# A change to a kernel

A Trainium2 kernel in Tile for eight cores. Each change is traced through the code before it is run; then its result is given, and at the end why.

## The inputs

From the reference program:

~~~python
kernel_name = 'mk_recurrent_d1_jaxref_r8_89405d'
_drawn_inputs = setup_float32
def setup_float32(seed: int=0):
    np.random.seed(seed)
    _w = jnp.asarray
    def _L0_attn_setup():
        import jax, jax.numpy as jnp
        import numpy as np
        D = 128
        H = 16
        DH = D // H
        key = jax.random.key(0)
        ks = jax.random.split(key, 7)
        s = 0.02
        return {'z': jax.random.normal(ks[0], (8, 128, D), dtype=jnp.float32), 'ln_w': jnp.ones((D,), dtype=jnp.float32), 'ln_b': jnp.zeros((D,), dtype=jnp.float32), 'W_qkv': jax.random.normal(ks[1], (D, 3 * D), dtype=jnp.float32) * s, 'b_qkv': jnp.zeros((3 * D,), dtype=jnp.float32), 'W_proj': jax.random.normal(ks[2], (D, D), dtype=jnp.float32) * s, 'b_proj': jnp.zeros((D,), dtype=jnp.float32)}
    _L0_attn_in = _L0_attn_setup()
    def _L0_ffn_setup():
        import jax, jax.numpy as jnp
        import numpy as np
        from jax import lax
        D = 128
        H = 512
        E = 8
        TOPK = 2
        key = jax.random.key(0)
        ks = jax.random.split(key, 7)
        s = 0.02
        return {'x': jax.random.normal(ks[0], (2, 256, D), dtype=jnp.float32), 'W1': jax.random.normal(ks[1], (E, D, H), dtype=jnp.float32) * s, 'b1': jnp.zeros((E, H), dtype=jnp.float32), 'W2': jax.random.normal(ks[2], (E, H, D), dtype=jnp.float32) * s, 'b2': jnp.zeros((E, D), dtype=jnp.float32), 'Wr': jax.random.normal(ks[3], (D, E), dtype=jnp.float32) * s, 'br': jnp.zeros((E,), dtype=jnp.float32)}
    _L0_ffn_in = _L0_ffn_setup()
    _d = {'L0_attn_z': _L0_attn_in['z'], 'L0_attn_ln_w': _L0_attn_in['ln_w'], 'L0_attn_ln_b': _L0_attn_in['ln_b'], 'L0_attn_W_qkv': _L0_attn_in['W_qkv'], 'L0_attn_b_qkv': _L0_attn_in['b_qkv'], 'L0_attn_W_proj': _L0_attn_in['W_proj'], 'L0_attn_b_proj': _L0_attn_in['b_proj'], 'L0_ffn_W1': _L0_ffn_in['W1'], 'L0_ffn_b1': _L0_ffn_in['b1'], 'L0_ffn_W2': _L0_ffn_in['W2'], 'L0_ffn_b2': _L0_ffn_in['b2'], 'L0_ffn_Wr': _L0_ffn_in['Wr'], 'L0_ffn_br': _L0_ffn_in['br']}
    _x0 = _d['L0_attn_z']
    _d['L0_attn_z'] = jax.random.normal(jax.random.fold_in(jax.random.key(0), 1), (4, 1024, 128), dtype=_x0.dtype)
    del _x0
    return _d
def setup_float32(seed=0):
    import zlib
    import numpy as np
    out = dict(_drawn_inputs(seed))
    spreads = {'L0_attn_ln_w': (1.0, 0.6),
     'L0_attn_ln_b': (0.0, 0.8),
     'L0_attn_b_qkv': (0.0, 0.8),
     'L0_attn_b_proj': (0.0, 0.8),
     'L0_ffn_b1': (0.0, 0.8),
     'L0_ffn_b2': (0.0, 0.1),
     'L0_ffn_br': (0.0, 0.1)}
    factors = {'L0_attn_W_qkv': 8.0, 'L0_attn_W_proj': 8.0, 'L0_ffn_W1': 2.961, 'L0_ffn_W2': 2.671}
    for name, (base, spread) in spreads.items():
        noise = np.random.default_rng([zlib.crc32(name.encode()), seed]).standard_normal(out[name].shape)
        drawn = base * np.exp(spread * noise) if base else spread * noise
        out[name] = jnp.asarray(drawn.astype(out[name].dtype))
    for name, factor in factors.items():
        out[name] = (out[name] * factor).astype(out[name].dtype)
    return out
def setup_inputs():
    return {k: jnp.asarray(v).astype(jnp.bfloat16) for k, v in setup_float32(0).items()}
~~~

## The kernel

This version passes the check below. Lines that stand in the diff are not repeated here, as marked.

~~~python
# ... lines 1 to 4 stand in the diff
from concourse.libnrt import (
    PhysicalAddress,
    get_dma_mask_from_physical,
    logical_to_physical_core_id,
# ... lines 9 to 15 stand in the diff
AX = mybir.AxisListType
P = 128
D = 128
H = 16
DH = 8
E = 8
HID = 512
EPS = 1e-5
LOG2E = 1.4426950408889634
QSCALE = 128.0 * LOG2E / math.sqrt(DH)
EXP_SCALE = math.log(2.0) / 128.0
DEN_LO = 1e-30
DEN_HI = 1e30
def input_shard_spec():
# ... lines 30 to 54 stand in the diff
    wp = const.tile([P, D], BF16, name="wp")
    wr = const.tile([P, E], BF16, name="wr")
    b1 = const.tile([P, HID], BF16, name="b1")
    b2 = const.tile([E, D], BF16, name="b2")
    lnw = const.tile([P, 1], BF16, name="lnw")
    lnb = const.tile([P, 1], BF16, name="lnb")
    bv = const.tile([P, 1], BF16, name="bv")
# ... lines 62 to 323 stand in the diff
            r = arm.logical % 8
            phys = logical_to_physical_core_id(arm.logical - r, arm.node_id_4, trn_type="TRN2")
            pa = PhysicalAddress.from_phys(phys)
            if r == 0:
                cc.wait_entry_barrier(synchronizes=[every[:]])
                cc.wait_inc(cc.sems[0], 7 * 8, acquire=[every[:]])
            else:
                mask = get_dma_mask_from_physical(arm.pa.phys, phys)
                m8 = 0
                for b in range(16):
                    if mask >> b & 1 and bin(m8).count("1") < 8:
                        m8 |= 1 << b
                cc.remote_dma(every[:, r - 1], mine[:], remote_sem=cc.sems[0], pid=pa.pnc, routing_id=pa.rid,
                              dma_engine_mask=m8)
    ov = out.rearrange("b s d -> (b s) d").rearrange("(r p n) d -> p r n d", r=8, p=P, n=4)
    with tc.If(nc.sync.snap(pid) == 0):
        nc.sync.dma_start(out=ov[:, 0], in_=mine[:])
        nc.sync.dma_start(out=ov[:, 1:8], in_=every[:])
    ctx.close()
~~~

## The check

Each version is built for the chip and then run in the instruction-level simulator with its race detector on. The run must end, and the outputs must be finite and agree with the reference within bounds. A version can fail by a data race, a semaphore race, a deadlock, NaN or inf, wrong values, a read of memory that it has not written, or a refusal by the build. The simulator fills memory that was never written with NaN and refuses most reads of bytes that still belong to an earlier tile. Tile gives a tile its slot at its first write; tiles of one tag take their slots in the order in which the code first writes them, while other ready work may be reordered; a deadlock over slots is found when the kernel is built. The race detector takes semaphore waits and drains, with what follows from them, as order. Queue order serves between TensorE's matmuls and transposes, except in the row-tile case below; on another engine it does not order a compute instruction's write after an earlier compute instruction's read, whatever the distance. It also counts as data races, when nothing orders them, two engines on one PSUM bank and 32-partition quadrant, reads included; two matmuls from different row tiles of one tiling mode into one bank and quadrant; and two Pool instructions in which different Q7 cores both read or both write the same 16 partitions, the cores being counted from each operand's start partition. A wait on an engine's compute instruction covers its earlier compute instructions. Most reads of SBUF or PSUM bytes last written under another tensor's name are refused, padding included.

## Change 1, to the kernel above

~~~diff
--- before.py
+++ after.py
@@ -1,4 +1,5 @@
 import math
+from contextlib import ExitStack
 import concourse.bass as bass
 import concourse.tile as tile
 from concourse import mybir
@@ -9,7 +10,6 @@
 )
 FP32 = mybir.dt.float32
 BF16 = mybir.dt.bfloat16
-I16 = mybir.dt.int16
 I32 = mybir.dt.int32
 ACT = mybir.ActivationFunctionType
 ALU = mybir.AluOpType
@@ -30,25 +30,20 @@
     return {"L0_attn_z": (("core_a", "core_b"), None, None)}
 def kernel(tc, ins, outs):
     nc = tc.nc
-    PE = mybir.EngineType.PE
     out = outs[0]
     z = ins["L0_attn_z"]
     pid = nc.sync.partition_id()
     half = nc.sync.snap(pid % 2)
     off_own = half * 512
     off_oth = 512 - half * 512
-    from contextlib import ExitStack
     ctx = ExitStack()
     const = ctx.enter_context(tc.tile_pool(name="const", bufs=1))
-    work = ctx.enter_context(tc.tile_pool(name="work", bufs=3))
+    work = ctx.enter_context(tc.tile_pool(name="work", bufs=2))
     ptp = ctx.enter_context(tc.tile_pool(name="ptp", bufs=6))
-    htp = ctx.enter_context(tc.tile_pool(name="htp", bufs=4))
+    htp = ctx.enter_context(tc.tile_pool(name="htp", bufs=6))
     psS = ctx.enter_context(tc.tile_pool(name="psS", bufs=3, space=bass.MemoryType.PSUM))
-    psA = ctx.enter_context(tc.tile_pool(name="psA", bufs=1, space=bass.MemoryType.PSUM))
-    psM = ctx.enter_context(tc.tile_pool(name="psM", bufs=1, space=bass.MemoryType.PSUM))
+    psA = ctx.enter_context(tc.tile_pool(name="psA", bufs=2, space=bass.MemoryType.PSUM))
     xall = const.tile([P, 8, D], BF16, name="xall")
-    nc.sync.dma_start(out=xall[:, 0:4, :], in_=z[0, bass.ds(off_own, 512), :].rearrange("(p n) d -> p n d", n=4))
-    nc.sync.dma_start(out=xall[:, 4:8, :], in_=z[0, bass.ds(off_oth, 512), :].rearrange("(p n) d -> p n d", n=4))
     w1 = const.tile([P, E, HID], BF16, name="w1")
     w2 = const.tile([P, E, 4, D], BF16, name="w2")
     wqkv = const.tile([P, 3 * D], BF16, name="wqkv")
@@ -62,262 +57,429 @@
     bqk = const.tile([1, 2 * D], BF16, name="bqk")
     bpb = const.tile([P, D], BF16, name="bpb")
     brb = const.tile([P, E], BF16, name="brb")
-    nc.vector.memset(b1[:], 0.0)
     W1 = ins["L0_ffn_W1"]
     W2 = ins["L0_ffn_W2"]
-    nc.gpsimd.dma_start(out=w1[:, 0:2, :], in_=W1[0:2].rearrange("e d h -> d e h"))
+    row = lambda ap: ap.rearrange("(o c) -> o c", o=1)
+    col = lambda ap: ap.rearrange("(p o) -> p o", o=1)
+    nc.sync.dma_start(out=xall[:, 0:4, :], in_=z[0, bass.ds(off_own, 512), :].rearrange("(p n) d -> p n d", n=4))
+    nc.sync.dma_start(out=xall[:, 4:8, :], in_=z[0, bass.ds(off_oth, 512), :].rearrange("(p n) d -> p n d", n=4))
+    nc.scalar.dma_start(out=w1[:, 0:2, :], in_=W1[0:2].rearrange("e d h -> d e h"))
+    nc.scalar.dma_start(out=lnw[:], in_=col(ins["L0_attn_ln_w"]))
+    nc.scalar.dma_start(out=lnb[:], in_=col(ins["L0_attn_ln_b"]))
     nc.sync.dma_start(out=wqkv[:], in_=ins["L0_attn_W_qkv"][:, :])
-    nc.sync.dma_start(out=b1[0:E, :], in_=ins["L0_ffn_b1"][:, :])
-    nc.scalar.dma_start(out=lnw[:], in_=ins["L0_attn_ln_w"].rearrange("(p o) -> p o", o=1))
-    nc.scalar.dma_start(out=lnb[:], in_=ins["L0_attn_ln_b"].rearrange("(p o) -> p o", o=1))
+    nc.sync.dma_start(out=wr[:], in_=ins["L0_ffn_Wr"][:, :])
+    nc.sync.dma_start(out=brb[:], in_=row(ins["L0_ffn_br"]).broadcast_to([P, E]))
+    nc.sync.dma_start(out=bqk[:], in_=row(ins["L0_attn_b_qkv"][0:2 * D]))
+    nc.sync.dma_start(out=w2[:, 0:4], in_=W2[0:4].rearrange("e (p c) d -> p e c d", c=4))
+    nc.sync.dma_start(out=w1[:, 5:8, :], in_=W1[5:8].rearrange("e d h -> d e h"))
+    nc.sync.dma_start(out=b2[:], in_=ins["L0_ffn_b2"][:, :])
+    nc.sync.dma_start(out=w2[:, 4:8], in_=W2[4:8].rearrange("e (p c) d -> p e c d", c=4))
+    nc.sync.dma_start(out=wp[:], in_=ins["L0_attn_W_proj"][:, :])
+    nc.sync.dma_start(out=bv[:], in_=col(ins["L0_attn_b_qkv"][2 * D:3 * D]))
+    nc.sync.dma_start(out=bpb[:], in_=row(ins["L0_attn_b_proj"]).broadcast_to([P, D]))
+    identf = const.tile([P, 64], FP32, name="identf")
+    ident = identf[:].bitcast(BF16)
+    nc.gpsimd.memset(identf[:], 0.0)
+    nc.gpsimd.affine_select(out=ident, in_=ident, compare_op=ALU.not_equal, fill=1.0,
+                            base=0, pattern=[[-1, P]], channel_multiplier=1)
+    b1f = const.tile([P, HID // 2], FP32, name="b1f")
+    b1 = b1f[:].bitcast(BF16)
+    nc.gpsimd.memset(b1f[:], 0.0)
+    nc.gpsimd.dma_start(out=b1[0:E, :], in_=ins["L0_ffn_b1"][:, :])
     nc.gpsimd.dma_start(out=w1[:, 2:5, :], in_=W1[2:5].rearrange("e d h -> d e h"))
-    nc.gpsimd.dma_start(out=w1[:, 5:8, :], in_=W1[5:8].rearrange("e d h -> d e h"))
-    nc.scalar.dma_start(out=bqk[:], in_=ins["L0_attn_b_qkv"][0:2 * D].rearrange("(o c) -> o c", o=1))
-    nc.sync.dma_start(out=wr[:], in_=ins["L0_ffn_Wr"][:, :])
-    nc.sync.dma_start(out=bv[:], in_=ins["L0_attn_b_qkv"][2 * D:3 * D].rearrange("(p o) -> p o", o=1))
-    nc.sync.dma_start(out=brb[:], in_=ins["L0_ffn_br"].rearrange("(o c) -> o c", o=1).broadcast_to([P, E]))
-    nc.gpsimd.dma_start(out=w2[:, 0:4], in_=W2[0:4].rearrange("e (p c) d -> p e c d", c=4))
-    nc.gpsimd.dma_start(out=w2[:, 4:8], in_=W2[4:8].rearrange("e (p c) d -> p e c d", c=4))
-    nc.sync.dma_start(out=wp[:], in_=ins["L0_attn_W_proj"][:, :])
-    nc.sync.dma_start(out=bpb[:], in_=ins["L0_attn_b_proj"].rearrange("(o c) -> o c", o=1).broadcast_to([P, D]))
-    nc.sync.dma_start(out=b2[:], in_=ins["L0_ffn_b2"][:, :])
-    ident = const.tile([P, P], BF16, name="ident")
-    nc.vector.memset(ident[:], 0.0)
-    nc.gpsimd.affine_select(out=ident[:], in_=ident[:], compare_op=ALU.not_equal, fill=1.0,
-                            base=0, pattern=[[-1, P]], channel_multiplier=1)
-    one = const.tile([1, 1], BF16, name="one")
-    nc.vector.memset(one[:], 1.0)
-    sel = const.tile([P, P], BF16, name="sel")
-    nc.vector.memset(sel[:], 0.0)
-    for j in range(4):
-        nc.vector.memset(sel[32 * j:32 * j + 8, 32 * j + 8:32 * j + 9], -0.5)
-    wqp = const.tile([P, 4, 4, 32], BF16, name="wqp")
-    wkp = const.tile([P, 4, 4, 32], BF16, name="wkp")
+    wqpf = const.tile([P, 256], FP32, name="wqpf")
+    wkpf = const.tile([P, 256], FP32, name="wkpf")
+    nc.gpsimd.memset(wqpf[:], 0.0)
+    nc.gpsimd.memset(wkpf[:], 0.0)
+    wqp = wqpf[:].bitcast(BF16).rearrange("p (g j r) -> p g j r", g=4, j=4)
+    wkp = wkpf[:].bitcast(BF16).rearrange("p (g j r) -> p g j r", g=4, j=4)
     bqp = const.tile([1, 4, 4, 32], BF16, name="bqp")
     bkp = const.tile([1, 4, 4, 32], BF16, name="bkp")
-    nc.gpsimd.memset(wqp[:], 0.0)
-    nc.gpsimd.memset(wkp[:], 0.0)
-    nc.vector.memset(bqp[:], 0.0)
-    nc.vector.memset(bkp[:], 0.0)
-    vaug = const.tile([P, 8, H, 9], BF16, name="vaug")
-    nc.gpsimd.memset(vaug[:], 1.0)
-    epsb = const.tile([P, 1], FP32, name="epsb")
+    nc.gpsimd.memset(bqp[:], 0.0)
+    nc.gpsimd.memset(bkp[:], 0.0)
+    nc.gpsimd.memset(bkp[:, :, :, 8:9], 1.0)
+    one = const.tile([1, 1], BF16, name="one")
+    nc.gpsimd.memset(one[:], 1.0)
+    onesb = const.tile([P, P], BF16, name="onesb")
+    nc.gpsimd.memset(onesb[:], 1.0)
+    nc.gpsimd.tensor_copy(wqp[:, :, :, 0:8], wqkv[:, 0:128].rearrange("p (g j r) -> p g j r", g=4, j=4))
+    nc.gpsimd.tensor_copy(wkp[:, :, :, 0:8], wqkv[:, 128:256].rearrange("p (g j r) -> p g j r", g=4, j=4))
+    nc.gpsimd.tensor_copy(bqp[:, :, :, 0:8], bqk[:, 0:128].rearrange("p (g j r) -> p g j r", g=4, j=4))
+    nc.gpsimd.tensor_copy(bkp[:, :, :, 0:8], bqk[:, 128:256].rearrange("p (g j r) -> p g j r", g=4, j=4))
+    vaugf = const.tile([P, 8 * H * 16], FP32, name="vaugf")
+    vaug = vaugf[:].bitcast(BF16).rearrange("p (c h r) -> p c h r", c=8, h=H)
+    nc.gpsimd.memset(vaugf[:], 0.0)
+    nc.gpsimd.memset(vaug[:, :, :, 8:9], 1.0)
+    self_ = const.tile([P, 64], FP32, name="self_")
+    sel = self_[:].bitcast(BF16)
+    nc.gpsimd.memset(self_[:], 0.0)
+    for j in range(4):
+        nc.gpsimd.memset(sel[32 * j:32 * j + 8, 32 * j + 8:32 * j + 9], -0.5)
+    sel18 = const.tile([P, 2, 9], BF16, name="sel18")
+    idq = ident.rearrange("p (jj ci r) -> p jj ci r", jj=2, ci=2)
+    nc.gpsimd.tensor_add(sel18[:], idq[:, :, 0, 0:9], idq[:, :, 1, 0:9])
+    keep = const.tile([P, 1], FP32, name="keep")
+    nc.gpsimd.memset(keep[:], 1.0)
     xn = const.tile([P, 4, D], BF16, name="xn")
     zp = const.tile([P, 8, D], BF16, name="zp")
     xnT = const.tile([P, 512], BF16, name="xnT")
     xT = const.tile([P, 512], BF16, name="xT")
     znT = const.tile([P, 1024], BF16, name="znT")
     lnw32 = const.tile([P, 2], FP32, name="lnw32")
-    nc.vector.tensor_copy(lnw32[:, 0:1], lnw[:])
-    nc.vector.tensor_copy(lnw32[:, 1:2], lnb[:])
-    mean_o = None
-    rst_o = None
-    for hf in range(2):
+    rst = const.tile([P, 2, 8], FP32, name="rst")
+    mean = const.tile([P, 8], FP32, name="mean")
+    def ln_stats(hf):
         bn = work.tile([P, 4, 6], FP32, name="bn", tag="bn")
         for n in range(4):
             nc.vector.bn_stats(out=bn[:, n, :], in_=xall[:, hf * 4 + n, :])
-        mean = const.tile([P, 4], FP32, name=f"mean{hf}")
+        m = mean[:, hf * 4:hf * 4 + 4]
         dif = work.tile([P, 4], FP32, name="dif", tag="dif")
         m2 = work.tile([P, 4], FP32, name="m2", tag="m2")
         var = work.tile([P, 4], FP32, name="var", tag="var")
-        nc.vector.tensor_add(mean[:], bn[:, :, 1], bn[:, :, 4])
+        vv = work.tile([P, 2, 4], FP32, name="vv", tag="vv")
         nc.vector.tensor_sub(dif[:], bn[:, :, 1], bn[:, :, 4])
-        nc.vector.tensor_scalar(out=mean[:], in0=mean[:], scalar1=0.5, scalar2=None, op0=ALU.mult)
         nc.vector.tensor_add(m2[:], bn[:, :, 2], bn[:, :, 5])
         nc.vector.scalar_tensor_tensor(out=dif[:], in0=dif[:], scalar=0.25, in1=dif[:], op0=ALU.mult, op1=ALU.mult)
         nc.vector.scalar_tensor_tensor(out=var[:], in0=m2[:], scalar=1.0 / D, in1=dif[:], op0=ALU.mult, op1=ALU.add)
-        vv = work.tile([P, 2, 4], FP32, name="vv", tag="vv")
         nc.vector.tensor_scalar(out=vv[:, 0, :], in0=var[:], scalar1=EPS, scalar2=None, op0=ALU.add)
-        nc.vector.tensor_scalar(out=vv[:, 1, :], in0=var[:], scalar1=1.0 + EPS, scalar2=EPS * EPS, op0=ALU.mult, op1=ALU.add)
+        nc.vector.tensor_scalar(out=vv[:, 1, :], in0=var[:], scalar1=1.0 + EPS, scalar2=EPS * EPS, op0=ALU.mult,
+                                op1=ALU.add)
         sq = work.tile([P, 2, 4], FP32, name="sq", tag="sq")
         nc.scalar.activation(sq[:], vv[:], ACT.Sqrt)
-        rst = const.tile([P, 2, 4], FP32, name=f"rst{hf}")
-        nc.vector.reciprocal(rst[:], sq[:])
-        if hf == 0:
-            mean_o, rst_o = mean, rst
-            for n in range(4):
-                nc.vector.tensor_scalar(out=xn[:, n, :], in0=xall[:, n, :], scalar1=mean[:, n:n + 1],
-                                        scalar2=rst[:, 0, n:n + 1], op0=ALU.subtract, op1=ALU.mult)
-        for n in range(4):
-            nc.vector.tensor_scalar(out=zp[:, hf * 4 + n, :], in0=xall[:, hf * 4 + n, :], scalar1=mean[:, n:n + 1],
-                                    scalar2=rst[:, 1, n:n + 1], op0=ALU.subtract, op1=ALU.mult)
-        if hf == 0:
-            tp = psM.tile([P, 512], BF16, name="tp", tag="m")
-            for n in range(4):
-                nc.tensor.transpose(tp[:, n * P:(n + 1) * P], xn[:, n, :], ident[:])
-            nc.vector.tensor_copy(xnT[:], tp[:])
-        tp = psM.tile([P, 512], BF16, name="tp", tag="m")
-        for n in range(4):
-            nc.tensor.transpose(tp[:, n * P:(n + 1) * P], zp[:, hf * 4 + n, :], ident[:])
+        nc.vector.tensor_add(m, bn[:, :, 1], bn[:, :, 4])
+        nc.vector.tensor_scalar(out=m, in0=m, scalar1=0.5, scalar2=None, op0=ALU.mult)
+        return sq
+    def ln_recip(hf, sq):
+        nc.vector.reciprocal(rst[:, :, hf * 4:hf * 4 + 4], sq[:])
+    def apply(dst, i, n):
+        nc.vector.tensor_scalar(out=dst[:, n, :], in0=xall[:, n, :], scalar1=mean[:, n:n + 1],
+                                scalar2=rst[:, i, n:n + 1], op0=ALU.subtract, op1=ALU.mult)
+    def transpose4(src, n0):
+        tp = psA.tile([P, 512], BF16, name="tp", tag="av")
+        for n in range(4):
+            nc.tensor.transpose(tp[:, n * P:(n + 1) * P], src[:, n0 + n, :], ident)
+        return tp
+    sq0 = ln_stats(0)
+    ln_recip(0, sq0)
+    for n in range(4):
+        apply(xn, 0, n)
+    sq1 = ln_stats(1)
+    tp = transpose4(xn, 0)
+    nc.vector.tensor_copy(xnT[:], tp[:])
+    tpx = transpose4(xall, 0)
+    ln_recip(1, sq1)
+    for n in range(4):
+        apply(zp, 1, n)
+    nc.vector.tensor_copy(xT[:], tpx[:])
+    nc.vector.tensor_copy(lnw32[:, 0:1], lnw[:])
+    nc.vector.tensor_copy(lnw32[:, 1:2], lnb[:])
+    bcol = const.tile([P, 8], FP32, name="bcol")
+    swr = const.tile([P, E], FP32, name="swr")
+    lg = const.tile([P, 4, E], FP32, name="lg")
+    wts = const.tile([P, 4, E], FP32, name="wts")
+    wtb = const.tile([P, 4, E], BF16, name="wtb")
+    wT = const.tile([E, 512], BF16, name="wT")
+    yacc = const.tile([P, 4, D], FP32, name="yacc")
+    qp = const.tile([P, 4, 512], BF16, name="qp")
+    kp = const.tile([P, 4, 1024], BF16, name="kp")
+    w1v = w1[:].rearrange("p e (h c) -> p e c h", c=4)
+    b1v = b1.rearrange("p (h c) -> p c h", c=4)
+    def zn_half(hf):
+        tp = transpose4(zp, hf * 4)
         nc.vector.tensor_scalar(out=znT[:, hf * 512:(hf + 1) * 512], in0=tp[:], scalar1=lnw32[:, 0:1],
                                 scalar2=lnw32[:, 1:2], op0=ALU.mult, op1=ALU.add)
-    nc.vector.tensor_copy(wqp[:, :, :, 0:8], wqkv[:, 0:128].rearrange("p (g j r) -> p g j r", g=4, j=4))
-    nc.vector.tensor_copy(wkp[:, :, :, 0:8], wqkv[:, 128:256].rearrange("p (g j r) -> p g j r", g=4, j=4))
-    nc.vector.tensor_copy(bqp[:, :, :, 0:8], bqk[:, 0:128].rearrange("p (g j r) -> p g j r", g=4, j=4))
-    nc.vector.tensor_copy(bkp[:, :, :, 0:8], bqk[:, 128:256].rearrange("p (g j r) -> p g j r", g=4, j=4))
-    nc.vector.memset(bkp[:, :, :, 8:9], 1.0)
-    bcol_ps = psM.tile([P, 8], FP32, name="bcol_ps", tag="m")
-    for i, (bp_) in enumerate((bqp, bkp)):
-        for g in range(4):
-            nc.tensor.matmul(bcol_ps[:, i * 4 + g:i * 4 + g + 1], lhsT=bp_[:, g].rearrange("p j r -> p (j r)"), rhs=one[:],
-                             start=True, stop=True)
-    bcol = const.tile([P, 8], FP32, name="bcol")
-    nc.vector.tensor_copy(bcol[:], bcol_ps[:])
-    tp = psM.tile([P, 512], BF16, name="tp", tag="m")
-    for n in range(4):
-        nc.tensor.transpose(tp[:, n * P:(n + 1) * P], xall[:, n, :], ident[:])
-    nc.vector.tensor_copy(xT[:], tp[:])
-    onesb = const.tile([P, P], BF16, name="onesb")
-    nc.vector.memset(onesb[:], 1.0)
-    rps = psM.tile([P, 5, E], FP32, name="rps", tag="m")
-    for n in range(4):
-        nc.tensor.matmul(rps[:, n, :], lhsT=xT[:, n * P:(n + 1) * P], rhs=wr[:], start=True, stop=True)
-    nc.tensor.matmul(rps[:, 4, :], lhsT=onesb[:], rhs=wr[:], start=True, stop=True)
-    swr = const.tile([P, E], FP32, name="swr")
-    nc.vector.tensor_copy(swr[:], rps[:, 4, :])
-    lg = const.tile([P, 4, E], FP32, name="lg")
-    mt = const.tile([P, 4, E], FP32, name="mt")
-    for n in range(4):
-        nc.vector.tensor_scalar(out=mt[:, n, :], in0=swr[:], scalar1=mean_o[:, n:n + 1], scalar2=None, op0=ALU.mult)
-    nc.vector.tensor_sub(lg[:], rps[:, 0:4, :], mt[:])
-    for n in range(4):
-        nc.vector.scalar_tensor_tensor(out=lg[:, n, :], in0=lg[:, n, :], scalar=rst_o[:, 0, n:n + 1], in1=brb[:],
-                                       op0=ALU.mult, op1=ALU.add)
-    top8 = const.tile([P, 4, 8], FP32, name="top8")
-    for n in range(4):
-        nc.vector.max(out=top8[:, n, :], in_=lg[:, n, :])
-    msk = const.tile([P, 4, E], FP32, name="msk")
-    nc.vector.tensor_tensor(out=msk[:], in0=lg[:], in1=top8[:, :, 1:2].broadcast_to([P, 4, E]), op=ALU.is_ge)
-    nc.vector.tensor_sub(lg[:], lg[:], top8[:, :, 0:1].broadcast_to([P, 4, E]))
-    rex = const.tile([P, 4, E], FP32, name="rex")
-    nc.scalar.activation(rex[:], lg[:], ACT.Exp)
-    nc.vector.tensor_mul(rex[:], rex[:], msk[:])
-    rsum = const.tile([P, 4], FP32, name="rsum")
-    nc.vector.tensor_reduce(out=rsum[:], in_=rex[:], axis=AX.X, op=ALU.add)
-    nc.vector.reciprocal(rsum[:], rsum[:])
-    wts = const.tile([P, 4, E], FP32, name="wts")
-    nc.vector.tensor_mul(wts[:], rex[:], rsum[:].rearrange("p (n o) -> p n o", o=1).broadcast_to([P, 4, E]))
-    wtb = const.tile([P, 4, E], BF16, name="wtb")
-    nc.vector.tensor_copy(wtb[:], wts[:])
-    wT = const.tile([E, 512], BF16, name="wT")
-    tp2 = psM.tile([E, 512], BF16, name="tp2", tag="m")
-    for n in range(4):
-        nc.tensor.transpose(tp2[:, n * P:(n + 1) * P], wtb[:, n, :], ident[:])
-    nc.vector.tensor_copy(wT[:], tp2[:])
-    yacc = const.tile([P, 4, D], FP32, name="yacc")
-    yps = psM.tile([P, 4, D], FP32, name="yps", tag="m")
-    for n in range(4):
-        nc.tensor.matmul(yps[:, n, :], lhsT=wT[:, n * P:(n + 1) * P], rhs=b2[:], start=(n == 0), stop=True,
-                         skip_group_check=True)
-    nc.vector.tensor_copy(yacc[:], yps[:])
-    w1v = w1[:].rearrange("p e (h c) -> p e c h", c=4)
-    b1v = b1[:].rearrange("p (h c) -> p c h", c=4)
-    for e in range(E):
-        hts = []
-        for cp in range(2):
-            hp = psS.tile([P, 1024], FP32, name="hp", tag="S")
+    def router():
+        rps = psA.tile([P, 5, E], FP32, name="rps", tag="av")
+        for n in range(4):
+            nc.tensor.matmul(rps[:, n, :], lhsT=xT[:, n * P:(n + 1) * P], rhs=wr[:], start=True, stop=True)
+        nc.tensor.matmul(rps[:, 4, :], lhsT=onesb[:], rhs=wr[:], start=True, stop=True)
+        nc.vector.tensor_copy(swr[:], rps[:, 4, :])
+        for n in range(4):
+            nc.vector.tensor_scalar(out=lg[:, n, :], in0=swr[:], scalar1=mean[:, n:n + 1], scalar2=None, op0=ALU.mult)
+        nc.vector.tensor_sub(lg[:], rps[:, 0:4, :], lg[:])
+        for n in range(4):
+            nc.vector.scalar_tensor_tensor(out=lg[:, n, :], in0=lg[:, n, :], scalar=rst[:, 0, n:n + 1], in1=brb[:],
+                                           op0=ALU.mult, op1=ALU.add)
+        top8 = work.tile([P, 4, 8], FP32, name="top8", tag="top8")
+        for n in range(4):
+            nc.vector.max(out=top8[:, n, :], in_=lg[:, n, :])
+        msk = work.tile([P, 4, E], FP32, name="msk", tag="msk")
+        nc.vector.tensor_tensor(out=msk[:], in0=lg[:], in1=top8[:, :, 1:2].broadcast_to([P, 4, E]), op=ALU.is_ge)
+        nc.vector.tensor_sub(lg[:], lg[:], top8[:, :, 0:1].broadcast_to([P, 4, E]))
+        th = work.tile([P, 4, E], FP32, name="th", tag="th")
+        nc.scalar.activation(th[:], lg[:], ACT.Tanh, scale=0.5)
+        dn = work.tile([P, 4, E], FP32, name="dn", tag="dn")
+        nc.vector.tensor_scalar(out=dn[:], in0=th[:], scalar1=-1.0, scalar2=1.0, op0=ALU.mult, op1=ALU.add)
+        nc.vector.reciprocal(dn[:], dn[:])
+        nc.vector.scalar_tensor_tensor(out=lg[:], in0=th[:], scalar=1.0, in1=dn[:], op0=ALU.add, op1=ALU.mult)
+        nc.vector.tensor_mul(lg[:], lg[:], msk[:])
+        rsum = work.tile([P, 4], FP32, name="rsum", tag="rsum")
+        nc.vector.tensor_reduce(out=rsum[:], in_=lg[:], axis=AX.X, op=ALU.add)
+        nc.vector.reciprocal(rsum[:], rsum[:])
+        nc.vector.tensor_mul(wts[:], lg[:], rsum[:].rearrange("p (n o) -> p n o", o=1).broadcast_to([P, 4, E]))
+        nc.vector.tensor_copy(wtb[:], wts[:])
+        tp2 = psA.tile([E, 512], BF16, name="tp2", tag="av")
+        for n in range(4):
+            nc.tensor.transpose(tp2[:, n * P:(n + 1) * P], wtb[:, n, :], ident)
+        nc.vector.tensor_copy(wT[:], tp2[:])
+        yps = psA.tile([P, 4, D], FP32, name="yps", tag="av")
+        for n in range(4):
+            nc.tensor.matmul(yps[:, n, :], lhsT=wT[:, n * P:(n + 1) * P], rhs=b2[:], start=(n == 0), stop=True,
+                             skip_group_check=True)
+        nc.vector.tensor_copy(yacc[:], yps[:])
+    def qk_bias():
+        bcol_ps = psA.tile([P, 8], FP32, name="bcol_ps", tag="av")
+        for i, (bp_) in enumerate((bqp, bkp)):
+            for g in range(4):
+                nc.tensor.matmul(bcol_ps[:, i * 4 + g:i * 4 + g + 1], lhsT=bp_[:, g].rearrange("p j r -> p (j r)"),
+                                 rhs=one[:], start=True, stop=True)
+        nc.vector.tensor_copy(bcol[:], bcol_ps[:])
+    class Gelu:
+        hts = {}
+        def __init__(self, e, cp):
+            self.e, self.cp = e, cp
+        def fill(self):
+            self.ps = psS.tile([P, 1024], FP32, name="hp", tag="S")
             for ci in range(2):
-                c = cp * 2 + ci
-                sl = hp[:, ci * 512:(ci + 1) * 512]
-                nc.tensor.matmul(sl, lhsT=w1v[:, e, c, :], rhs=xnT[:], start=True, stop=False)
-                nc.tensor.matmul(sl, lhsT=b1v[:, c, :], rhs=ident[:, e:e + 1].broadcast_to([P, 512]), start=False, stop=True)
+                c = self.cp * 2 + ci
+                sl = self.ps[:, ci * 512:(ci + 1) * 512]
+                nc.tensor.matmul(sl, lhsT=w1v[:, self.e, c, :], rhs=xnT[:], start=True, stop=False)
+                nc.tensor.matmul(sl, lhsT=b1v[:, c, :], rhs=ident[:, self.e:self.e + 1].broadcast_to([P, 512]),
+                                 start=False, stop=True)
+        def act(self):
             ht = htp.tile([P, 1024], BF16, name="ht", tag="ht")
-            nc.scalar.activation(ht[:], hp[:], ACT.Gelu)
-            hts.append(ht)
-        yps = psM.tile([P, 4, D], FP32, name="yps", tag="m")
-        for n in range(4):
-            for c in range(4):
-                nc.tensor.matmul(yps[:, n, :], lhsT=hts[c // 2][:, (c % 2) * 512 + n * P:(c % 2) * 512 + (n + 1) * P],
-                                 rhs=w2[:, e, c, :], start=(n == 0 and c == 0), stop=(c == 3), skip_group_check=True)
-        for n in range(4):
-            nc.vector.scalar_tensor_tensor(out=yacc[:, n, :], in0=yps[:, n, :], scalar=wts[:, n, e:e + 1],
-                                           in1=yacc[:, n, :], op0=ALU.mult, op1=ALU.add)
-    qp = const.tile([P, 4, 512], BF16, name="qp")
-    kp = const.tile([P, 4, 1024], BF16, name="kp")
-    for g in range(4):
-        ps = psS.tile([P, 1024], FP32, name="kps", tag="S")
-        for i in range(2):
-            nc.tensor.matmul(ps[:, i * 512:(i + 1) * 512], lhsT=wkp[:, g].rearrange("p j r -> p (j r)"),
-                             rhs=znT[:, i * 512:(i + 1) * 512], start=True, stop=True)
-        nc.vector.tensor_scalar(out=kp[:, g, :], in0=ps[:], scalar1=bcol[:, 4 + g:5 + g], scalar2=None, op0=ALU.add)
-        ps = psS.tile([P, 1024], FP32, name="qps", tag="S")
-        nc.tensor.matmul(ps[:, 0:512], lhsT=wqp[:, g].rearrange("p j r -> p (j r)"), rhs=znT[:, 0:512],
-                         start=True, stop=False, skip_group_check=True)
-        qs = work.tile([P, 512], BF16, name="qs", tag="qs")
-        nc.scalar.activation(qs[:], ps[:, 0:512], ACT.Square, bias=bcol[:, g:g + 1])
-        nc.tensor.matmul(ps[:, 0:512], lhsT=sel[:], rhs=qs[:], start=False, stop=True, skip_group_check=True)
-        nc.vector.tensor_scalar(out=qp[:, g, :], in0=ps[:, 0:512], scalar1=bcol[:, g:g + 1], scalar2=QSCALE,
-                                op0=ALU.add, op1=ALU.mult)
-        if g == 0:
+            nc.scalar.activation(ht[:], self.ps[:], ACT.Gelu)
+            Gelu.hts[self.cp] = ht
+        def use(self):
+            if self.cp == 0:
+                return
+            e, hts = self.e, dict(Gelu.hts)
+            yps = psA.tile([P, 4, D], FP32, name="yps", tag="av")
+            for n in range(4):
+                for c in range(4):
+                    nc.tensor.matmul(yps[:, n, :],
+                                     lhsT=hts[c // 2][:, (c % 2) * 512 + n * P:(c % 2) * 512 + (n + 1) * P],
+                                     rhs=w2[:, e, c, :], start=(n == 0 and c == 0), stop=(c == 3),
+                                     skip_group_check=True)
+            for n in range(4):
+                nc.vector.scalar_tensor_tensor(out=yacc[:, n, :], in0=yps[:, n, :], scalar=wts[:, n, e:e + 1],
+                                               in1=yacc[:, n, :], op0=ALU.mult, op1=ALU.add)
+    class KJob:
+        def __init__(self, g):
+            self.g = g
+        def fill(self):
+            self.ps = psS.tile([P, 1024], FP32, name="kps", tag="S")
             for i in range(2):
-                ps = psS.tile([P, 1024], FP32, name="vps", tag="S")
-                for c in range(4):
-                    nc.tensor.matmul(ps[:, c * P:(c + 1) * P], lhsT=znT[:, (i * 4 + c) * P:(i * 4 + c + 1) * P],
-                                     rhs=wqkv[:, 256:384], start=(c == 0), stop=True, skip_group_check=True)
-                nc.vector.tensor_copy(vaug[:, i * 4:(i + 1) * 4, :, 0:8],
-                                      ps[:, 0:512].rearrange("p (c h r) -> p c h r", c=4, h=H))
-    cps = psM.tile([P, D], FP32, name="cps", tag="m")
-    nc.tensor.matmul(cps[:], lhsT=bv[:].broadcast_to([P, P]), rhs=wp[:], start=True, stop=True)
+                nc.tensor.matmul(self.ps[:, i * 512:(i + 1) * 512], lhsT=wkp[:, self.g].rearrange("p j r -> p (j r)"),
+                                 rhs=znT[:, i * 512:(i + 1) * 512], start=True, stop=True)
+        def act(self):
+            nc.vector.tensor_scalar(out=kp[:, self.g, :], in0=self.ps[:], scalar1=bcol[:, 4 + self.g:5 + self.g],
+                                    scalar2=None, op0=ALU.add)
+        def use(self):
+            pass
+    class QJob(KJob):
+        def fill(self):
+            self.ps = psS.tile([P, 1024], FP32, name="qps", tag="S")
+            nc.tensor.matmul(self.ps[:, 0:512], lhsT=wqp[:, self.g].rearrange("p j r -> p (j r)"), rhs=znT[:, 0:512],
+                             start=True, stop=False, skip_group_check=True)
+        def act(self):
+            g, ps = self.g, self.ps
+            qs = work.tile([P, 512], BF16, name="qs", tag="qs")
+            nc.scalar.activation(qs[:], ps[:, 0:512], ACT.Square, bias=bcol[:, g:g + 1])
+            nc.tensor.matmul(ps[:, 0:512], lhsT=sel, rhs=qs[:], start=False, stop=True, skip_group_check=True)
+            nc.vector.tensor_scalar(out=qp[:, g, :], in0=ps[:, 0:512], scalar1=bcol[:, g:g + 1], scalar2=QSCALE,
+                                    op0=ALU.add, op1=ALU.mult)
+    class VJob:
+        def fill(self):
+            self.ps = psS.tile([P, 1024], FP32, name="vps", tag="S")
+            for c in range(8):
+                nc.tensor.matmul(self.ps[:, c * P:(c + 1) * P], lhsT=znT[:, c * P:(c + 1) * P],
+                                 rhs=wqkv[:, 256:384], start=(c % 4 == 0), stop=True, skip_group_check=True)
+        def act(self):
+            nc.vector.tensor_copy(vaug[:, :, :, 0:8], self.ps[:].rearrange("p (c h r) -> p c h r", c=8, h=H))
+        def use(self):
+            pass
+    class Att:
+        def __init__(self, qt, dst):
+            self.qt, self.dst = qt, dst
+            self.av = None
+            self.ot = const.tile([P, 4, 2, 256], BF16, name="ot", tag="ot")
+        def jobs(self, qb):
+            return [ExpJob(self, qb, g, cp, hp) for g in range(4) for cp in range(4) for hp in range(2)]
+    class ExpJob:
+        def __init__(self, att, qb, g, cp, hp):
+            self.att, self.qb, self.g, self.cp, self.hp = att, qb, g, cp, hp
+        def fill(self):
+            self.ps = psS.tile([P, 2, 2, 256], FP32, name="S", tag="S")
+            for ci in range(2):
+                c = self.cp * 2 + ci
+                for jj in range(2):
+                    r = 32 * (self.hp * 2 + jj)
+                    nc.tensor.matmul(self.ps[:, jj, ci, :], lhsT=kp[r:r + 32, self.g, c * P:(c + 1) * P],
+                                     rhs=self.att.qt[r:r + 32, self.g, self.qb * 256:(self.qb + 1) * 256],
+                                     start=True, stop=True)
+        def act(self):
+            self.pt = ptp.tile([P, 2, 2, 256], BF16, name="pt", tag="pt")
+            nc.scalar.activation(self.pt[:], self.ps[:], ACT.Exp, scale=EXP_SCALE)
+        def use(self):
+            att, cp, hp, g = self.att, self.cp, self.hp, self.g
+            if cp == 0 and hp == 0:
+                att.av = psA.tile([P, 2, 256], FP32, name="av", tag="av")
+            for jj in range(2):
+                h = g * 4 + hp * 2 + jj
+                for ci in range(2):
+                    c = cp * 2 + ci
+                    r = 32 * (jj * 2 + ci)
+                    nc.tensor.matmul(att.av[r:r + 32, hp, :], lhsT=vaug[:, c, h, :], rhs=self.pt[:, jj, ci, :],
+                                     start=(cp == 0 and hp == 0), stop=(cp == 3), skip_group_check=True)
+            if cp == 3 and hp == 1:
+                nc.vector.tensor_copy(att.ot[:, g], att.av[:])
+    class SumJob:
+        def __init__(self, att, qb):
+            self.att, self.qb = att, qb
+        def fill(self):
+            self.ps = psS.tile([P, 2, H, 9], FP32, name="os", tag="S")
+            first = True
+            for n in range(2):
+                for g in range(4):
+                    for hp in range(2):
+                        h = g * 4 + hp * 2
+                        nc.tensor.matmul(self.ps[:, n, h:h + 2, :].rearrange("p h r -> p (h r)"),
+                                         lhsT=self.att.ot[:, g, hp, n * P:(n + 1) * P],
+                                         rhs=sel18[:].rearrange("p h r -> p (h r)"), start=first, stop=True,
+                                         skip_group_check=True)
+                        first = False
+        def act(self):
+            nc.vector.tensor_copy(self.att.dst[:, self.qb * 2:self.qb * 2 + 2], self.ps[:])
+        def use(self):
+            pass
+    def run(jobs):
+        n = len(jobs)
+        for k in range(min(3, n)):
+            jobs[k].fill()
+        for k in range(0, n, 2):
+            jobs[k].act()
+            if k + 1 < n:
+                jobs[k + 1].act()
+            for m in (k + 3, k + 4):
+                if m < n:
+                    jobs[m].fill()
+            for m in (k - 1, k):
+                if m >= 0:
+                    jobs[m].use()
+        if n % 2 == 0:
+            jobs[n - 1].use()
+    class Do:
+        def __init__(self, *fns):
+            self.fns = fns
+        def fill(self):
+            pass
+        def act(self):
+            pass
+        def use(self):
+            for f in self.fns:
+                f()
     crow = const.tile([P, D], FP32, name="crow")
-    nc.vector.tensor_add(crow[:], cps[:], bpb[:])
     gate = const.tile([P, 4, D], FP32, name="gate")
     base = const.tile([P, 4, D], FP32, name="base")
-    nc.scalar.activation(gate[:], yacc[:], ACT.Tanh, scale=0.5)
-    nc.vector.scalar_tensor_tensor(out=gate[:], in0=gate[:], scalar=1.0, in1=yacc[:], op0=ALU.add, op1=ALU.mult)
-    nc.vector.tensor_scalar(out=gate[:], in0=gate[:], scalar1=0.5, scalar2=None, op0=ALU.mult)
-    for n in range(4):
-        nc.vector.tensor_scalar(out=base[:, n, :], in0=xall[:, n, :], scalar1=mean_o[:, n:n + 1],
-                                scalar2=rst_o[:, 0, n:n + 1], op0=ALU.subtract, op1=ALU.mult)
-        nc.vector.tensor_add(base[:, n, :], base[:, n, :], crow[:])
-    nc.vector.tensor_mul(base[:], base[:], gate[:])
-    nc.vector.tensor_add(base[:], base[:], xall[:, 0:4, :])
+    def gate_base():
+        cps = psA.tile([P, D], FP32, name="cps", tag="av")
+        nc.tensor.matmul(cps[:], lhsT=bv[:].broadcast_to([P, P]), rhs=wp[:], start=True, stop=True)
+        nc.vector.tensor_add(crow[:], cps[:], bpb[:])
+        nc.scalar.activation(gate[:], yacc[:], ACT.Tanh, scale=0.5)
+        nc.vector.scalar_tensor_tensor(out=gate[:], in0=gate[:], scalar=1.0, in1=yacc[:], op0=ALU.add, op1=ALU.mult)
+        nc.vector.tensor_scalar(out=gate[:], in0=gate[:], scalar1=0.5, scalar2=None, op0=ALU.mult)
+        for n in range(4):
+            nc.vector.tensor_scalar(out=base[:, n, :], in0=xall[:, n, :], scalar1=mean[:, n:n + 1],
+                                    scalar2=rst[:, 0, n:n + 1], op0=ALU.subtract, op1=ALU.mult)
+            nc.vector.tensor_add(base[:, n, :], base[:, n, :], crow[:])
+        nc.vector.tensor_mul(base[:], base[:], gate[:])
+        nc.vector.tensor_add(base[:], base[:], xall[:, 0:4, :])
     osum = const.tile([P, 4, H, 9], FP32, name="osum")
-    for qb in range(2):
-        av = psA.tile([P, 2, H, 9], FP32, name="av", tag="av")
-        first = True
+    mine = const.tile([P, 4, D], BF16, name="mine")
+    def finish(dst, qb):
+        s = slice(qb * 2, qb * 2 + 2)
+        rden = work.tile([P, 2, H], FP32, name="rden", tag="rden")
+        on = work.tile([P, 2, D], BF16, name="on", tag="on")
+        onT = work.tile([P, 256], BF16, name="onT", tag="onT")
+        tmp = work.tile([P, 2, D], FP32, name="tmp", tag="tmp")
+        nc.vector.reciprocal(rden[:], dst[:, s, :, 8])
+        nc.vector.tensor_tensor(out=on[:].rearrange("p n (h r) -> p n h r", h=H), in0=dst[:, s, :, 0:8],
+                                in1=rden[:].rearrange("p n (h o) -> p n h o", o=1).broadcast_to([P, 2, H, 8]),
+                                op=ALU.mult)
+        tp = psA.tile([P, 256], BF16, name="tp", tag="av")
+        for n in range(2):
+            nc.tensor.transpose(tp[:, n * P:(n + 1) * P], on[:, n, :], ident)
+        nc.vector.tensor_copy(onT[:], tp[:])
+        fps = psA.tile([P, 2, D], FP32, name="fps", tag="av")
+        for n in range(2):
+            nc.tensor.matmul(fps[:, n, :], lhsT=onT[:, n * P:(n + 1) * P], rhs=wp[:], start=(n == 0), stop=True,
+                             skip_group_check=True)
+        nc.vector.tensor_mul(tmp[:], fps[:], gate[:, s])
+        nc.vector.tensor_add(mine[:, s], tmp[:], base[:, s])
+    att = Att(qp, osum)
+    gelus = [Gelu(e, cp) for e in range(E) for cp in range(2)]
+    zn_half(0)
+    for n in range(4, 8):
+        apply(zp, 1, n)
+    zn_half(1)
+    qk_bias()
+    order = gelus[0:2] + [Do(router)] + gelus[2:4] + [VJob()] + gelus[4:6]
+    for g in range(4):
+        order += [KJob(g), gelus[6 + g * 2], QJob(g), gelus[7 + g * 2]]
+    order += gelus[14:]
+    e0 = att.jobs(0)
+    e1 = att.jobs(1)
+    order += e0[:6] + [Do(gate_base)] + e0[6:]
+    order += e1[:2] + [SumJob(att, 0)] + e1[2:5] + [Do(lambda: finish(osum, 0))] + e1[5:]
+    order += [SumJob(att, 1)]
+    run(order)
+    finish(osum, 1)
+    bad = const.tile([P, 1], FP32, name="bad")
+    ok = const.tile([P, 4, H], FP32, name="ok")
+    ok2 = const.tile([P, 4, H], FP32, name="ok2")
+    nc.vector.tensor_scalar(out=ok[:], in0=osum[:, :, :, 8], scalar1=DEN_LO, scalar2=None, op0=ALU.is_ge)
+    nc.vector.tensor_scalar(out=ok2[:], in0=osum[:, :, :, 8], scalar1=DEN_HI, scalar2=None, op0=ALU.is_le)
+    nc.vector.tensor_mul(ok[:], ok[:], ok2[:])
+    nc.vector.tensor_reduce(out=bad[:], in_=ok[:].rearrange("p n h -> p (n h)"), axis=AX.X, op=ALU.min)
+    badb = const.tile([P, 1], BF16, name="badb")
+    nc.vector.tensor_scalar(out=badb[:], in0=bad[:], scalar1=-1.0, scalar2=1.0, op0=ALU.mult, op1=ALU.add)
+    bps = psA.tile([1, 1], FP32, name="bps", tag="av")
+    nc.tensor.matmul(bps[:], lhsT=badb[:], rhs=onesb[:, 0:1], start=True, stop=True)
+    badi = const.tile([1, 1], I32, name="badi")
+    nc.vector.tensor_copy(badi[:], bps[:])
+    nbad = nc.values_load(badi[:], min_val=0, max_val=P)
+    with tc.If(nbad != 0):
+        smax = const.tile([P, 4, 4, P], BF16, name="smax")
+        qm = const.tile([P, 4, 512], BF16, name="qm")
+        osum2 = const.tile([P, 4, H, 9], FP32, name="osum2")
+        nc.vector.memset(smax[:], 0.0)
+        for j in range(4):
+            nc.vector.memset(keep[32 * j:32 * j + 32], 1.0)
+        nc.vector.memset(keep[:], 1.0)
+        for n in range(4):
+            for g in range(4):
+                for j in range(4):
+                    r = 32 * j
+                    sp = psS.tile([P, 1024], FP32, name="sp", tag="S")
+                    for i in range(2):
+                        nc.tensor.matmul(sp[:, i * 512:(i + 1) * 512], lhsT=qp[r:r + 8, g, n * P:(n + 1) * P],
+                                         rhs=kp[r:r + 8, g, i * 512:(i + 1) * 512], start=True, stop=True)
+                    mx = work.tile([P, 1], FP32, name="mx", tag="mx")
+                    nc.vector.tensor_reduce(out=mx[:], in_=sp[:], axis=AX.X, op=ALU.max)
+                    nc.vector.tensor_scalar(out=smax[:, n, g, r + 8:r + 9], in0=mx[:], scalar1=-1.0, scalar2=None,
+                                            op0=ALU.mult)
         for g in range(4):
-            for cp in range(4):
-                pts = []
-                for hp_ in range(2):
-                    S = psS.tile([P, 2, 2, 256], FP32, name="S", tag="S")
-                    for jj in range(2):
-                        j = hp_ * 2 + jj
-                        for ci in range(2):
-                            c = cp * 2 + ci
-                            nc.tensor.matmul(S[:, jj, ci, :], lhsT=kp[32 * j:32 * j + 32, g, c * P:(c + 1) * P],
-                                             rhs=qp[32 * j:32 * j + 32, g, qb * 256:(qb + 1) * 256],
-                                             start=True, stop=True)
-                    pt = ptp.tile([P, 2, 2, 256], BF16, name="pt", tag="pt")
-                    nc.scalar.activation(pt[:], S[:], ACT.Exp, scale=EXP_SCALE)
-                    pts.append(pt)
-                for hp_ in range(2):
-                    for jj in range(2):
-                        h = g * 4 + hp_ * 2 + jj
-                        for ci in range(2):
-                            c = cp * 2 + ci
-                            for nn in range(2):
-                                nc.tensor.matmul(av[:, nn, h, :], lhsT=pts[hp_][:, jj, ci, nn * P:(nn + 1) * P],
-                                                 rhs=vaug[:, c, h, :], start=first, stop=(c == 7), skip_group_check=True)
-                                first = False
-        nc.vector.tensor_copy(osum[:, qb * 2:qb * 2 + 2], av[:])
-    mine = const.tile([P, 4, D], BF16, name="mine")
-    rden = const.tile([P, 4, H], FP32, name="rden")
-    on = const.tile([P, 4, D], BF16, name="on")
-    onT = const.tile([P, 512], BF16, name="onT")
-    nc.vector.reciprocal(rden[:], osum[:, :, :, 8])
-    nc.vector.tensor_tensor(out=on[:].rearrange("p n (h r) -> p n h r", h=H), in0=osum[:, :, :, 0:8],
-                            in1=rden[:].rearrange("p n (h o) -> p n h o", o=1).broadcast_to([P, 4, H, 8]), op=ALU.mult)
-    tp = psM.tile([P, 512], BF16, name="tp", tag="m")
-    for n in range(4):
-        nc.tensor.transpose(tp[:, n * P:(n + 1) * P], on[:, n, :], ident[:])
-    nc.vector.tensor_copy(onT[:], tp[:])
-    fps = psM.tile([P, 4, D], FP32, name="fps", tag="m")
-    for n in range(4):
-        nc.tensor.matmul(fps[:, n, :], lhsT=onT[:, n * P:(n + 1) * P], rhs=wp[:], start=(n == 0), stop=True,
-                         skip_group_check=True)
-    tmp = const.tile([P, 4, D], FP32, name="tmp")
-    nc.vector.tensor_mul(tmp[:], fps[:], gate[:])
-    nc.vector.tensor_add(mine[:], tmp[:], base[:])
+            tp = psA.tile([P, 512], BF16, name="tp", tag="av")
+            for n in range(4):
+                nc.tensor.transpose(tp[:, n * P:(n + 1) * P], smax[:, n, g, :], ident)
+            nc.vector.tensor_copy(qm[:, g], tp[:])
+            for j in range(4):
+                nc.vector.tensor_copy(qm[32 * j:32 * j + 8, g], qp[32 * j:32 * j + 8, g])
+        att2 = Att(qm, osum2)
+        for qb in range(2):
+            run(att2.jobs(qb) + [SumJob(att2, qb)])
+            finish(osum2, qb)
     every = const.tile([P, 7, 4, D], BF16, name="every")
     with tc.collective(replica_groups=[list(range(8))], shared_outs=[every[:]], sems=1) as cc:
         for arm in tc.SwitchCoreId([mybir.EngineType.Pool], n=256):
~~~

### Trace

1. Hunks in order.
   - Imports: `ExitStack` moves to the top; `I16` and `PE` go.
   - Pools: `work` 3 to 2 bufs, `htp` 4 to 6, `psA` 1 to 2, `psM` dropped.
   - DMAs are spread anew over the queues of `nc.sync`, `nc.scalar` and `nc.gpsimd`.
   - Constants `identf`, `b1f`, `wqpf`, `wkpf`, `vaugf`, `self_` are FP32 tiles with BF16 bitcasts, set by Pool; `sel18` is new.
   - Layer norm becomes helpers over `mean`, `rst`, `xn`, `zp`.
   - The router becomes `router()`, writing `lg`, `wts`, `wtb`, `wT`, `yacc`.
   - The FFN, K, Q, V, attention and sums become jobs with `fill`, `act`, `use`, driven by `run(jobs)` over `order`.
   - AV is turned round: `att.av[r:r+32, hp, :]`, then `ot`, then `SumJob` with `sel18`.
   - A fallback under `tc.If(nbad != 0)` is added.

2. PSUM space. `psS` keeps 3 slots of 4 KiB, so 6 banks; `psA` has 2 slots of at most 2 KiB (`yps` is 4*128*4 = 2048 bytes), so 2 banks. The total is 8 of 8. SBUF growth is a few KiB (`vaug` from 2304 to 8192 bytes, `ot` 4096, two more `ht` slots of 2048, small fallback tiles) against large tiles of about 8 KiB each. Space closes.

3. Shapes of the bitcasts. `vaugf` has 8*16*16 = 2048 FP32, or 4096 BF16 = 8*16*32, so `r` is 32 and `vaug[:, c, h, :]` gives 32 output partitions. `wqpf` has 256 FP32 = 512 BF16 = 4*4*32. `b1f` has 256 FP32 = 512 BF16 = `HID`. `identf` has 64 FP32 = 128 BF16. These close.

4. Do the AV groups clear one another? For one `g`, quadrant r = 32*(jj*2+ci) is reached by one (jj, ci). At cp=0, hp=0 `start` is true and clears that quadrant of the one bank; at cp=0, hp=1 `start` is false on columns 256 to 511. The Trainium skill's PSUM page says a matmul without `first_mm` overwrites where the bit is clear and adds where it is set, with the clear covering the bank by the written quadrants. So hp=1 overwrites, and cp=1 to 3 add. `sel18` then adds the column at jj*64+r to the one at jj*64+32+r, joining the two ci halves. The arithmetic is right.

5. `ExpJob.fill` uses row tiles r = 32*(hp*2+jj). `ps[:, jj]` is 2*256*4 = 2048 bytes, so each jj has its own bank and the two row tiles of one job never share one. A later job gets the slot only after `act` has read it. This closes.

6. Pool constants: `memset(sel[32*j:32*j+8, ...])` starts at partition 32j, so its core is counted as 0, while the whole-tile `memset(self_[:])` wrote those rows with core 2j. Is that pair ordered? It is a write after write on one tile, and Tile makes the semaphores for tracked dependencies. Whether a wait falls between these same-engine writes is not printed, so no finding is taken from it.

7. Now the order list by index. 0 and 1 are `Gelu(0,0)` and `Gelu(0,1)`; 2 is `Do(router)`; 3 and 4 are `Gelu(1,0)` and `Gelu(1,1)`; 5 is `VJob`; 6 and 7 are expert 2. Indices 8 to 23 hold the K and Q jobs with eight gelus; 24 and 25 are `gelus[14:]`. Then `e0[0..5]` are 26 to 31, `gate_base` is 32, and `e0[6..31]` are 33 to 58. `e1[0..1]` are 59 and 60, `SumJob(att, 0)` is 61, `e1[2..4]` are 62 to 64, `finish` is 65, `e1[5..31]` are 66 to 92, and `SumJob(att, 1)` is 93. n = 94.

8. `run` by hand, first trips. Before the loop, fill 0, 1, 2. At k=0: act 0, act 1; fill 3, 4; `for m in (k - 1, k)` gives use 0, which returns since `cp == 0`. At k=2: act 2 (pass), act 3; fill 5, 6; then use 1, then use 2.

9. Is the router written before expert 0 consumes it? Use 1 is `Gelu(0,1).use()`, which issues
   `scalar=wts[:, n, e:e + 1], in1=yacc[:, n, :]` with `out=yacc[:, n, :]`.
   Use 2 is `Do(router)`, which alone writes `wts` (`nc.vector.tensor_mul(wts[:], ...)`) and gives `yacc` its initial value (`nc.vector.tensor_copy(yacc[:], yps[:])`). Use 1 comes first in the same trip. No other line before it writes either tile: `wts` and `yacc` are only declared with `const.tile`. So the first access to `wts` is a read, and `yacc` is read as `in1` before its first write. Could Tile swap them? Tile's dependencies follow the traced order: the router's write of `wts` comes after the read, so it is held behind it. The read cannot be fed by that write.

10. A second fault in the same trip: `Gelu.hts` is a class dictionary. At k=2, act 3 (`Gelu(1,0)`) sets `Gelu.hts[0]` before use 1 copies `dict(Gelu.hts)`. Expert 0 thus takes its cp=0 half from expert 1. Later, `yacc` is overwritten by the router's copy, so expert 0's contribution is lost as well. Both are wrong values, met no earlier than step 9.

11. `SumJob(att, 0)`, index 61. At k=58: act 58, 59; fill 61, 62; then use 57, 58. The fill reads `self.att.ot[:, g, hp, ...]` for g=3, but `nc.vector.tensor_copy(att.ot[:, g], att.av[:])` for g=3 belongs to use 58 (`e0[31]`), emitted later in the same trip. So `ot[:, 3]` is read before anything wrote it. Index 93 is filled at k=90, before use 92, and reads the first block's `ot[:, 3]`. The distance of two jobs in `e1[:2]` is too short by this loop.

12. Other places. `VJob` (index 5) is filled at k=2, after `zn_half(1)`; `bcol` is written by `qk_bias()` before `run`. `gate_base`, use 32 at k=32, reads `yacc` after use 25, and `finish` at 65 follows the act of 61. The Tanh form in the router, (1+t)/(1-t), equals the exponential and stays finite as its argument is at most 0. The fallback's `qm` is fully written by a copy of 128 rows per g. These bring no earlier fault.

13. Weighing. Steps 9 and 11 are reads of bytes that nothing has written, certain on every schedule since the traced order fixes them. Step 9 is met first, already in the second trip of `run`: `wts` has no writer at all ahead of its read, and by the slot rule it has no slot yet. NaN would be the consequence if the read were let through, and wrong values the further one. The forecast is failure by a read of memory never written.

Verdict before the run: it reads memory that it has not written, or goes out of bounds (chance of passing: 3 in 100).

### Result

The version read memory that it had not written, or went out of bounds.

~~~text
concourse.bass_interp.WorkerFailure: Worker process crashed during simulation: 1 (exit code 1), 2 (exit code 1), 3 (exit code 1), 4 (exit code 1), 5 (exit code 1), 6 (exit code 1), 7 (exit code 1), 8 (exit code 1)
Worker 1 raised RuntimeError: Attempt to read data for sbuf tensor yacc_259 (id: 57) accessed memory that's uninitialized
(The other workers' errors are in this exception's `raised`, and on stderr.)
~~~

## Trying a fix

Step 9 found this: the `yacc_259` of worker 1's message is `yacc`, and all eight workers crashed. The router's use must precede expert 0's; index 1 supplies that. Steps 10 and 11 name faults mended too, along with the fallback's `SumJob`, which has step 11's slip.

~~~diff
--- before.py
+++ after.py
@@ -250,9 +250,9 @@
             ht = htp.tile([P, 1024], BF16, name="ht", tag="ht")
             nc.scalar.activation(ht[:], self.ps[:], ACT.Gelu)
-            Gelu.hts[self.cp] = ht
+            Gelu.hts[self.e, self.cp] = ht
         def use(self):
             if self.cp == 0:
                 return
-            e, hts = self.e, dict(Gelu.hts)
+            e, hts = self.e, [Gelu.hts[self.e, i] for i in range(2)]
             yps = psA.tile([P, 4, D], FP32, name="yps", tag="av")
             for n in range(4):
@@ -425,5 +425,5 @@
     zn_half(1)
     qk_bias()
-    order = gelus[0:2] + [Do(router)] + gelus[2:4] + [VJob()] + gelus[4:6]
+    order = gelus[0:1] + [Do(router)] + gelus[1:4] + [VJob()] + gelus[4:6]
     for g in range(4):
         order += [KJob(g), gelus[6 + g * 2], QJob(g), gelus[7 + g * 2]]
@@ -432,7 +432,7 @@
     e1 = att.jobs(1)
     order += e0[:6] + [Do(gate_base)] + e0[6:]
-    order += e1[:2] + [SumJob(att, 0)] + e1[2:5] + [Do(lambda: finish(osum, 0))] + e1[5:]
-    order += [SumJob(att, 1)]
+    order += e1[:5] + [SumJob(att, 0)] + e1[5:8] + [Do(lambda: finish(osum, 0))] + e1[8:]
     run(order)
+    run([SumJob(att, 1)])
     finish(osum, 1)
     bad = const.tile([P, 1], FP32, name="bad")
@@ -479,5 +479,6 @@
         att2 = Att(qm, osum2)
         for qb in range(2):
-            run(att2.jobs(qb) + [SumJob(att2, qb)])
+            run(att2.jobs(qb))
+            run([SumJob(att2, qb)])
             finish(osum2, qb)
     every = const.tile([P, 7, 4, D], BF16, name="every")
~~~

At k=2 use 1 is now the router and use 2 is expert 0. `SumJob(att, 0)` at index 64 is filled at k=60, after use 58 and before use of `e1[7]`, index 67, rewrites `ot[:, 0]`. The last sum follows `run`. Slots stay at three in `psS` and two in `psA`. The main risk is a fault hidden so far, such as step 6's Pool writes of `sel` by different cores. Chance of passing: 66 in 100.

The patched version passed the check.

The run confirms that the five edits together pass; it tested none alone, does not show whether the fallback's arm ran, and was not made on a chip. The patch cures the fault: the router's writes now come before the first use of expert 0. It gives up a little of the job order: the first `SumJob` stands three `e1` jobs later, and the last one leaves the shared `run(order)`.

## Why change 1 failed

The check's rule decides: memory never written may as a rule not be read as a VectorE operand, and in straight code a writer traced after a reader cannot feed it. Before the change, straight code protected these lines: the router's results and the copy of `yps` stood ahead of the expert loop, `hts` was a fresh list per expert.

A chip would be harmed by the code's own order: whatever `yacc` and `wts` held, the router's copy then overwrites `yacc` and loses expert 0's term (not run).

The trace in hindsight. The forecast before the first run was right. Step 9 decided it, with step 8's unrolling of `run`. Step 13 put weight on `wts`, "no writer at all ahead of its read", which is also true, but the message names the other tile.

Step 2 is false in "SBUF growth is a few KiB": the items it lists, fallback tiles included, are 5888 for `vaug`, 4096 for `ot`, 4096 for `ht` and 10496 for `smax`, `qm` and `osum2`, 24576 bytes.

Step 10 stopped at expert 0. Experts 2 to 5 are mixed too, as use 7 at k=8 follows act 9, and expert 6 takes both halves from expert 7, as use 23 at k=24 follows acts 24 and 25. The patched version mends this with a key of expert and half. Step 6 left open whether a wait falls between the Pool writes of `sel`; the patch leaves those memsets as they were, and the patched version passed with the race detector on.

To carry over. When jobs are moved into a software-pipelined driver, unroll its emission order far enough to check that each accumulator's initialising write is emitted before its first read, and that shared per-stage state is not replaced by the next job's `act` first. Do the same wherever a job's `fill` reads what an earlier job's `use` writes: in the middle of the order, as for index 61, and at its end, as for index 93.
